# A change to a kernel

A Trainium2 kernel in Tile for eight cores. Each change is traced through the code before it is run; then its result is given, and at the end why.

## The inputs

From the reference program:

~~~python
kernel_name = 'mk_seq_preln_d1_jaxref_r8_76c04f'
_drawn_inputs = setup_float32
def setup_float32(seed: int=0):
    np.random.seed(seed)
    _w = jnp.asarray
    def _L0_attn_setup():
        import jax, jax.numpy as jnp
        import numpy as np
        D_MODEL = 128
        H = 16
        DH = D_MODEL // H
        WIN = 7
        PAD = WIN // 2
        B, L = (2, 512)
        key = jax.random.key(0)
        ks = jax.random.split(key, 12)
        s = lambda k, shape: jax.random.normal(k, shape, dtype=jnp.float32) * 0.02
        return {'x': jax.random.normal(ks[0], (B, L, D_MODEL), dtype=jnp.float32), 'wq': s(ks[1], (D_MODEL, D_MODEL)), 'wk': s(ks[2], (D_MODEL, D_MODEL)), 'wv': s(ks[3], (D_MODEL, D_MODEL)), 'wo': s(ks[4], (D_MODEL, D_MODEL)), 'bo': s(ks[5], (D_MODEL,)), 'cw1': s(ks[6], (H, 32, 1)), 'cb1': s(ks[7], (H, 32)), 'cw2': s(ks[8], (H, 32, 32)), 'cb2': s(ks[9], (H, 32)), 'cw3': s(ks[10], (H, 1, 32)), 'cb3': s(ks[11], (H, 1))}
    _L0_attn_in = _L0_attn_setup()
    def _L0_ffn_setup():
        import jax, jax.numpy as jnp
        import numpy as np
        HIDDEN = 128
        FFN = 512
        NUM_EXPERTS = 8
        TOP_K = 2
        BATCH, SEQ = (2, 256)
        key = jax.random.key(0)
        ks = jax.random.split(key, 6)
        s_h = 1.0 / np.sqrt(HIDDEN)
        s_f = 1.0 / np.sqrt(FFN)
        return {'hidden_states': jax.random.normal(ks[0], (BATCH, SEQ, HIDDEN), jnp.float32), 'gate_w': jax.random.uniform(ks[1], (HIDDEN, NUM_EXPERTS), jnp.float32, -s_h, s_h), 'gate_b': jax.random.uniform(ks[2], (NUM_EXPERTS,), jnp.float32, -s_h, s_h), 'w1': jax.random.uniform(ks[3], (NUM_EXPERTS, HIDDEN, FFN), jnp.float32, -s_h, s_h), 'w3': jax.random.uniform(ks[4], (NUM_EXPERTS, HIDDEN, FFN), jnp.float32, -s_h, s_h), 'w2': jax.random.uniform(ks[5], (NUM_EXPERTS, FFN, HIDDEN), jnp.float32, -s_f, s_f)}
    _L0_ffn_in = _L0_ffn_setup()
    _d = {'L0_attn_x': _L0_attn_in['x'], 'L0_attn_wq': _L0_attn_in['wq'], 'L0_attn_wk': _L0_attn_in['wk'], 'L0_attn_wv': _L0_attn_in['wv'], 'L0_attn_wo': _L0_attn_in['wo'], 'L0_attn_bo': _L0_attn_in['bo'], 'L0_attn_cw1': _L0_attn_in['cw1'], 'L0_attn_cb1': _L0_attn_in['cb1'], 'L0_attn_cw2': _L0_attn_in['cw2'], 'L0_attn_cb2': _L0_attn_in['cb2'], 'L0_attn_cw3': _L0_attn_in['cw3'], 'L0_attn_cb3': _L0_attn_in['cb3'], 'L0_ffn_gate_w': _L0_ffn_in['gate_w'], 'L0_ffn_gate_b': _L0_ffn_in['gate_b'], 'L0_ffn_w1': _L0_ffn_in['w1'], 'L0_ffn_w3': _L0_ffn_in['w3'], 'L0_ffn_w2': _L0_ffn_in['w2']}
    _x0 = _d['L0_attn_x']
    _d['L0_attn_x'] = jax.random.normal(jax.random.fold_in(jax.random.key(0), 1), (4, 1024, 128), dtype=_x0.dtype)
    del _x0
    return _d
def setup_float32(seed=0):
    import zlib
    import numpy as np
    out = dict(_drawn_inputs(seed))
    spreads = {}
    factors = {'L0_attn_wq': 8.0,
     'L0_attn_wk': 8.0,
     'L0_attn_wv': 2.694,
     'L0_attn_cw1': 64.0,
     'L0_attn_cb1': 64.0,
     'L0_attn_cw2': 64.0,
     'L0_attn_cb2': 64.0,
     'L0_attn_cw3': 64.0,
     'L0_ffn_gate_b': 3.245,
     'L0_attn_cb3': 8.0}
    for name, (base, spread) in spreads.items():
        noise = np.random.default_rng([zlib.crc32(name.encode()), seed]).standard_normal(out[name].shape)
        drawn = base * np.exp(spread * noise) if base else spread * noise
        out[name] = jnp.asarray(drawn.astype(out[name].dtype))
    for name, factor in factors.items():
        out[name] = (out[name] * factor).astype(out[name].dtype)
    return out
def setup_inputs():
    return {k: jnp.asarray(v).astype(jnp.bfloat16) for k, v in setup_float32(0).items()}
~~~

## The kernel

This version passes the check below.

~~~python
from concourse import mybir
import concourse.bass as bass
from concourse.ap import AP
from concourse.libnrt import CoreAddress, get_dma_mask_from_physical, logical_to_physical_core_id
F32 = mybir.dt.float32
BF = mybir.dt.bfloat16
U32 = mybir.dt.uint32
ALU = mybir.AluOpType
ACTF = mybir.ActivationFunctionType
AX = mybir.AxisListType
ET = mybir.EngineType
P = 128
D = 128
H = 16
W = 7
T = 512
NE = 8
FF = 512
EPS = 1e-5
def input_shard_spec():
    return {"L0_attn_x": (("core_a", "core_b"), None, None)}
def win(tile_ap, start, n):
    base = tile_ap[:, start:start + n]
    return AP(base.tensor, base.offset, [list(base.ap[0]), [1, W], [1, n]])
def bc(ap, axis, n):
    a = ap.unsqueeze(axis)
    s = list(a.shape)
    s[axis] = n
    return a.to_broadcast(s)
def kernel(tc, ins, outs):
    nc = tc.nc
    out = outs[0]
    I = {k.replace("L0_attn_", "").replace("L0_ffn_", "f_"): v[(slice(None),) * len(v.shape)] for k, v in ins.items()}
    x = I["x"]
    V, S, G, PE, SP = nc.vector, nc.scalar, nc.gpsimd, nc.tensor, nc.sync
    from contextlib import ExitStack
    with ExitStack() as es:
        cst = es.enter_context(tc.sbuf_pool(name="cst", bufs=1))
        wk = es.enter_context(tc.sbuf_pool(name="wk", bufs=2))
        hp = es.enter_context(tc.sbuf_pool(name="hp", bufs=4))
        ps = es.enter_context(tc.tile_pool(name="ps", bufs=1, space=bass.MemoryType.PSUM))
        def sb(shape, dt, name):
            return cst.tile(shape, dt, name=name)
        def bank(b, shape, dt=F32):
            return ps.tile(shape, dt, name="bank%d" % b, tag="bank%d" % b)
        xs = [sb([P, 2, 2, D], BF, "xs%d" % c) for c in range(2)]
        xr = x[0].rearrange("(h c p j) d -> c p h (j d)", h=2, p=P, c=2)
        xh = sb([6, D], BF, "xh")
        wn = sb([P, 4, D], BF, "wn")
        cw2s = sb([P, 4, 32], BF, "cw2s")
        cw1s = sb([P, 4], BF, "cw1s")
        cb1s = sb([P, 4], BF, "cb1s")
        cb2s = sb([P, 4], BF, "cb2s")
        cw3s = sb([P, 4], BF, "cw3s")
        cb3s = sb([1, H], BF, "cb3s")
        bob = sb([1, D], BF, "bob")
        gws = sb([P, NE], BF, "gws")
        gbs = sb([1, NE], BF, "gbs")
        w1s = sb([P, NE, FF], BF, "w1s")
        w3s = sb([P, NE, FF], BF, "w3s")
        w2s = sb([P, NE, 4, D], BF, "w2s")
        for c in range(2):
            SP.dma_start(out=xs[c][:].rearrange("p h j d -> p h (j d)"), in_=xr[c])
        for i, k in enumerate(("wq", "wk")):
            SP.dma_start(out=wn[:, i], in_=I[k][:, :])
        SP.dma_start(out=xh[:], in_=x[0, 509:515, :])
        with nc.allow_non_contiguous_dma(reason="tiny"):
            SP.dma_start(out=cw1s[:], in_=I["cw1"].rearrange("(t h) j o -> (h j) (t o)", h=4))
            SP.dma_start(out=cb1s[:], in_=I["cb1"].rearrange("(t h) j -> (h j) t", h=4))
            SP.dma_start(out=cw2s[:], in_=I["cw2"].rearrange("(t h) j i -> (h j) t i", h=4))
        SP.dma_start(out=wn[:, 2], in_=I["wv"][:, :])
        with nc.allow_non_contiguous_dma(reason="tiny"):
            SP.dma_start(out=cb2s[:], in_=I["cb2"].rearrange("(t h) j -> (h j) t", h=4))
            SP.dma_start(out=cw3s[:], in_=I["cw3"].rearrange("(t h) o i -> (h i) (t o)", h=4))
        SP.dma_start(out=cb3s[:], in_=I["cb3"].rearrange("h o -> o h"))
        SP.dma_start(out=wn[:, 3], in_=I["wo"][:, :])
        SP.dma_start(out=bob[:], in_=I["bo"].unsqueeze(0))
        SP.dma_start(out=gws[:], in_=I["f_gate_w"][:, :])
        SP.dma_start(out=gbs[:], in_=I["f_gate_b"].unsqueeze(0))
        for e0, e1 in ((0, 2), (2, 4), (4, 6), (6, 8)):
            SP.dma_start(out=w1s[:, e0:e1], in_=I["f_w1"][e0:e1].rearrange("e d f -> d e f"))
            SP.dma_start(out=w3s[:, e0:e1], in_=I["f_w3"][e0:e1].rearrange("e d f -> d e f"))
            SP.dma_start(out=w2s[:, e0:e1].rearrange("p e c d -> p e (c d)"),
                         in_=I["f_w2"][e0:e1].rearrange("e (p c) d -> p e (c d)", c=4))
        def stats(dst, src, rows=P):
            st = wk.tile([P, 6], F32, name="lnst", bufs=4)
            V.bn_stats(st[:rows], src)
            V.bn_aggr(dst, st[:rows])
        def rstd(mv, n):
            rs = wk.tile([P, n], F32, name="lnrs%d" % n)
            G.tensor_scalar(rs[:], mv[:, :, 1], EPS, 1.0, ALU.add, ALU.mult)
            G.tensor_tensor(rs[:], rs[:], mhalf[:, 0:n], ALU.pow)
            return rs
        B = {}
        def lnapply(dst, src, mv, rs):
            return V.tensor_scalar(dst, src, mv, rs, ALU.subtract, ALU.mult)
        g1 = sb([P, 4, W], F32, "g1")
        h1c = sb([P, 4, W], BF, "h1c")
        g2 = sb([P, 4, W], F32, "g2")
        h2c = sb([P, 4, W], F32, "h2c")
        warm = sb([P, 1], F32, "warm")
        cw3m = sb([P, 4, 4], BF, "cw3m")
        gm = sb([P, W, 4, 4], BF, "gm")
        cmx = sb([P, H], F32, "cmx")
        cz = sb([P, W, H], F32, "cz")
        csum = sb([P, H], F32, "csum")
        conn2 = sb([P, 2, W, H], BF, "conn2")
        wT = sb([P, 4, D], BF, "wT")
        xnT = sb([P, T + 6], BF, "xnT")
        qT = sb([P, T], BF, "qT")
        kT = sb([P, T + 6], BF, "kT")
        vT = sb([P, T + 6], BF, "vT")
        xnh = sb([6, D], BF, "xnh")
        xn1 = [sb([P, 2, D], BF, "xn1%d" % c) for c in range(2)]
        utri = sb([P, P], BF, "utri")
        io8 = sb([P, NE], F32, "io8")
        iop = sb([P, 1], F32, "iop")
        io1 = sb([P, P, 4], BF, "io1")
        every = sb([P, 8, 2, 2, D], BF, "every")
        cc = es.enter_context(tc.collective(replica_groups=[list(range(8))], shared_outs=[every[:]], sems=2))
        of = out.rearrange("b s d -> (b s) d").rearrange("(r c p j) d -> c p r (j d)", p=P, r=8, c=2)
        def p_xn1(c):
            for j in range(2):
                lnapply(xn1[c][:, j], xs[c][:, bass.ds(B["halfv"], 1), j], mv1[:, 2 * c + j, 0:1], B["rs1", c][:, j:j + 1])
        def p_pt(c, b):
            B["p", c] = bank(b, [P, 2, P], BF)
            for j in range(2):
                PE.transpose(B["p", c][:, j], xn1[c][:, j], idb[:])
        def p_xnT(c, eng):
            eng(xnT[:, 3 + c * 256:3 + (c + 1) * 256].rearrange("d (p j) -> d j p", j=2), B["p", c][:])
        def p_mm(i, c, b):
            o, n = (3 + c * 256, 256) if i == 0 else (c * 259, 259)
            B["m", i, c] = bank(b, [P, n])
            PE.matmul(B["m", i, c][:], lhsT=wT[:, i], rhs=xnT[:, o:o + n], start=True, stop=True)
        def p_ev(i, c, eng):
            o, n = (c * 256, 256) if i == 0 else (c * 259, 259)
            eng((qT, kT, vT)[i][:, o:o + n], B["m", i, c][:])
        def pair(shape, dt, name):
            return [sb(shape, dt, "%s%d" % (name, c)) for c in range(2)]
        prod, ee, u2, fw = pair([P, W, 256], BF, "prod"), pair([P, 2, W, H], BF, "ee"), pair([P, 2, 2, W * H], BF, "u2"), pair([P, 2, W, H], BF, "fw")
        mx, z, den = pair([P, 2, H], F32, "mx"), pair([P, 2, W, H], F32, "z"), pair([P, 2, H], F32, "den")
        fwT, prod2 = pair([W * H, 256], BF, "fwT"), pair([P, W, 256], BF, "prod2")
        x2, xn2, xn2T, mv2 = pair([P, 2, D], F32, "x2"), pair([P, 2, D], BF, "xn2"), pair([P, 256], BF, "xn2T"), pair([P, 2, 2], F32, "mv2")
        m8, i8, oh, sel = pair([P, 2, 8], F32, "m8"), pair([P, 2, 8], U32, "i8"), pair([P, 2, 2, NE], BF, "oh"), pair([P, 2, NE], BF, "sel")
        posm, Gt, wsl = pair([P, 2, NE], BF, "posm"), pair([P, 2, 2, P, 4], BF, "Gt"), pair([P, NE], F32, "wsl")
        dr = [es.enter_context(tc.tile_pool(name="dr%d" % c, bufs=1, space=bass.MemoryType.DRAM)).tile([P, 2 * NE], BF, name="dr%d" % c) for c in range(2)]
        owt = pair([P, 2, 2, NE], F32, "owt")
        dl, th, ww, cw = pair([P, 2], F32, "dl"), pair([P, 2], F32, "th"), pair([P, 2, 2], F32, "ww"), pair([P, 2, NE], BF, "cw")
        xg, ysb, CT, mines = pair([P, NE, P], BF, "xg"), pair([P, NE, P], BF, "ysb"), pair([P, P, 2, NE], BF, "CT"), pair([P, 2, D], BF, "mine")
        def warm_pe(n, b, N=4):
            w_ = bank(b, [P, 4, P])
            for _ in range(n):
                PE.matmul(w_[:, 0:N], lhsT=ones[:], rhs=bc(ones[:], 1, N), start=True, stop=True)
        def s_prod(c, h, eng=V):
            t = c * 256 + h[0]
            n = h[1] - h[0]
            eng.tensor_tensor(prod[c][:, :, h[0]:h[1]], bc(qT[:, t:t + n], 1, W), win(kT, t, n), ALU.mult)
        def s_sc(c, j, b):
            if j == 0:
                B["sc", c] = bank(b, [P, 2, W, H])
            for w in range(W):
                PE.matmul(B["sc", c][:, j, w], lhsT=prod[c][:, w, j * P:(j + 1) * P], rhs=hB[:], start=True, stop=True)
        def s_mx(c):
            V.tensor_reduce(mx[c][:], B["sc", c][:].rearrange("p j w h -> p j h w"), AX.X, ALU.max)
        def s_z(c):
            V.tensor_tensor(z[c][:], B["sc", c][:], bc(mx[c][:], 2, W), ALU.subtract)
        def s_ee(c):
            S.activation(ee[c][:], z[c][:], ACTF.Exp, scale=float(8.0 ** -0.5))
        def s_u2(c):
            V.tensor_tensor(u2[c][:], bc(ee[c][:].rearrange("p j w h -> p j (w h)"), 1, 2), bc(conn2[:].rearrange("p k w h -> p k (w h)"), 2, 2), ALU.mult)
        def s_den(c):
            V.tensor_reduce(den[c][:], u2[c][:, 1].rearrange("p j (w h) -> p j h w", w=W), AX.X, ALU.add)
        def s_rec(c):
            V.reciprocal(den[c][:], den[c][:])
        def s_fw(c):
            V.tensor_tensor(fw[c][:], u2[c][:, 0].rearrange("p j (w h) -> p j w h", w=W), bc(den[c][:], 2, W), ALU.mult)
        def s_pft(c, b):
            B["pft", c] = bank(b, [W * H, 2, P], BF)
            for j in range(2):
                PE.transpose(B["pft", c][:, j], fw[c][:, j].rearrange("p w h -> p (w h)"), idb[:])
        def s_fwT(c):
            S.copy(fwT[c][:], B["pft", c][:].rearrange("q j p -> q (j p)"))
        def s_pa(c, b):
            B["pa", c] = bank(b, [P, 2, D])
            for j in range(2):
                PE.matmul(B["pa", c][:, j], lhsT=idb[:], rhs=xs[c][:, bass.ds(B["halfp"], 1), j], start=(j == 0), stop=False, skip_group_check=True)
                PE.matmul(B["pa", c][:, j], lhsT=ones[0:1, :], rhs=bob[:], start=False, stop=False, skip_group_check=True)
        def s_pf(c, g, b):
            B["pf", c, g] = bank(b, [P, 2, 256])
            for w in range(2 * g, min(2 * g + 2, W)):
                PE.matmul(B["pf", c, g][:, w - 2 * g], lhsT=esel[:, w], rhs=fwT[c][:], start=True, stop=True)
        def s_fx(c, g):
            n = min(2, W - 2 * g)
            fx = hp.tile([P, 2, 256], BF, name="fx")
            S.copy(fx[:, 0:n], B["pf", c, g][:, 0:n])
            B["pf", c, g] = fx
        def s_p2(c, g, eng=V):
            n = min(2, W - 2 * g)
            eng.tensor_tensor(prod2[c][:, 2 * g:2 * g + n], B["pf", c, g][:, 0:n], win(vT, c * 256, 256)[:, 2 * g:2 * g + n], ALU.mult)
        def s_proj(c, g, last=False):
            ws = range(2 * g, min(2 * g + 2, W))
            for w in ws:
                for j in range(2):
                    PE.matmul(B["pa", c][:, j], lhsT=prod2[c][:, w].rearrange("d (p j) -> d j p", j=2)[:, j], rhs=wT[:, 3], start=False, stop=(last and w == ws[-1]), skip_group_check=True)
        def s_stats(c):
            sts = [wk.tile([P, 6], F32, name="lnst", bufs=4) for _ in range(2)]
            for j in range(2):
                V.bn_stats(sts[j][:], B["pa", c][:, j])
            for j in range(2):
                V.bn_aggr(mv2[c][:, j], sts[j][:])
        def s_rstd(c):
            B["rs", c] = rstd(mv2[c], 2)
        def s_apply(c):
            for j in range(2):
                lnapply(xn2[c][:, j], B["pa", c][:, j], mv2[c][:, j, 0:1], B["rs", c][:, j:j + 1])
        def s_x2(c):
            S.copy(x2[c][:], B["pa", c][:])
        def s_pt(c, b):
            B["pt", c] = bank(b, [P, 2, P], BF)
            for j in range(2):
                PE.transpose(B["pt", c][:, j], xn2[c][:, j], idb[:])
        def s_xn2T(c):
            S.copy(xn2T[c][:], B["pt", c][:].rearrange("d j p -> d (j p)"))
        def s_pgb(c, b):
            B["pg", c] = bank(b, [P, 2, NE])
            PE.matmul(B["pg", c][:], lhsT=ones[0:1, :], rhs=bc(gbs[:], 1, 2), start=True, stop=False, skip_group_check=True)
        def s_pg(c):
            for j in range(2):
                PE.matmul(B["pg", c][:, j], lhsT=xn2T[c][:, j * P:(j + 1) * P], rhs=gws[:], start=False, stop=True, skip_group_check=True)
        def s_top(c):
            for j in range(2):
                V.max(m8[c][:, j], B["pg", c][:, j])
            for j in range(2):
                V.max_index(i8[c][:, j], m8[c][:, j], B["pg", c][:, j])
        def s_oh(c):
            V.tensor_tensor(oh[c][:], bc(bc(io8[:], 1, 2), 1, 2), bc(i8[c][:, :, 0:2].rearrange("p j k -> p k j"), 3, NE), ALU.is_equal)
        def s_sel(c):
            V.tensor_tensor(sel[c][:], oh[c][:, 0], oh[c][:, 1], ALU.add)
        def s_pp(c, b):
            pp = B["pp", c] = bank(b, [P, 2, NE])
            for l, j, i in ((utri, 0, 0), (ones, 1, 0), (utri, 1, 1)):
                for k in range(2):
                    PE.matmul(pp[:, j], lhsT=l[:], rhs=oh[c][:, k, i], start=(i == 0 and k == 0), stop=(i == j and k == 1))
        def s_posm(c):
            V.tensor_tensor(posm[c][:], B["pp", c][:], sel[c][:], ALU.mult)
        def s_G(c, q):
            V.tensor_tensor(Gt[c][:, q], bc(io1[:], 1, 2), bc(posm[c][:, :, 4 * q:4 * q + 4], 2, P), ALU.is_equal)
        def s_dl(c):
            G.tensor_tensor(dl[c][:], m8[c][:, :, 0], m8[c][:, :, 1], ALU.subtract)
        def s_th(c):
            S.activation(th[c][:], dl[c][:], ACTF.Tanh, scale=0.5)
        def s_cw(c):
            G.tensor_scalar(ww[c][:, 0], th[c][:], 0.5, 0.5, ALU.mult, ALU.add)
            G.tensor_scalar(ww[c][:, 1], th[c][:], -0.5, 0.5, ALU.mult, ALU.add)
            G.tensor_tensor(owt[c][:], oh[c][:], bc(ww[c][:], 3, NE), ALU.mult)
            G.tensor_tensor(cw[c][:], owt[c][:, 0], owt[c][:, 1], ALU.add)
        def s_bc(c):
            SP.dma_start(out=dr[c][:], in_=posm[c][:].rearrange("p j e -> p (j e)"))
            SP.dma_start(out=CT[c][:].rearrange("s p j e -> s (p j e)"), in_=dr[c][:].rearrange("p x -> (p x)").unsqueeze(0).to_broadcast([P, P * 2 * NE]))
        def s_eq(c):
            V.tensor_scalar(CT[c][:], CT[c][:], iop[:, 0:1], None, ALU.is_equal)
        def s_wsl(c, b):
            B["wsl", c] = bank(b, [P, NE])
            for e in range(NE):
                for j in range(2):
                    PE.matmul(B["wsl", c][:, e:e + 1], lhsT=Gt[c][:, e // 4, j, :, e % 4], rhs=cw[c][:, j, e:e + 1], start=(j == 0), stop=(j == 1))
        def s_wcp(c):
            V.tensor_copy(wsl[c][:], B["wsl", c][:])
        def s_px(c, q, b):
            B["px", c, q] = bank(b, [P, P, 4])
            for j in range(2):
                PE.matmul(B["px", c, q][:], lhsT=xn2[c][:, j], rhs=Gt[c][:, q, j], start=(j == 0), stop=(j == 1))
        def s_G2(c, q, h):
            V.tensor_tensor(Gt[c][:, q, :, :, 2 * h:2 * h + 2], bc(io1[:, :, 0:2], 1, 2), bc(posm[c][:, :, 4 * q + 2 * h:4 * q + 2 * h + 2], 2, P), ALU.is_equal)
        def s_px2(c, q, h, b):
            B["px", c, q, h] = bank(b, [P, P, 2])
            for j in range(2):
                PE.matmul(B["px", c, q, h][:], lhsT=xn2[c][:, j], rhs=Gt[c][:, q, j, :, 2 * h:2 * h + 2], start=(j == 0), stop=(j == 1))
        def s_xg2(c, q, h):
            S.copy(xg[c][:, 4 * q + 2 * h:4 * q + 2 * h + 2], B["px", c, q, h][:].rearrange("d s e -> d e s"))
        def s_xg(c, q):
            S.copy(xg[c][:, 4 * q:4 * q + 4], B["px", c, q][:].rearrange("d s e -> d e s"))
        def m_p1(k):
            c, e = k // NE, k % NE
            p1 = B["p1", k] = bank(k % 2, [P, 4, P])
            for f in range(4):
                PE.matmul(p1[:, f], lhsT=w1s[:, e].rearrange("d (p c) -> d c p", c=4)[:, f], rhs=xg[c][:, e], start=True, stop=True)
        def m_p3(k):
            c, e = k // NE, k % NE
            p3 = B["p3", k] = bank(2 + k % 2, [P, 4, P])
            for f in range(4):
                PE.matmul(p3[:, f], lhsT=w3s[:, e].rearrange("d (p c) -> d c p", c=4)[:, f], rhs=xg[c][:, e], start=True, stop=True)
        def m_s1(k, parts=1):
            B["s1", k] = hp.tile([P, 4, P], BF, name="s1")
            n = 4 // parts
            for f in range(0, 4, n):
                S.activation(B["s1", k][:, f:f + n], B["p1", k][:, f:f + n], ACTF.Silu)
        def m_hh(k, parts=1):
            B["hh", k] = hp.tile([P, 4, P], BF, name="hh")
            n = 4 // parts
            for f in range(0, 4, n):
                V.tensor_tensor(B["hh", k][:, f:f + n], B["s1", k][:, f:f + n], B["p3", k][:, f:f + n], ALU.mult)
        def m_down(k, b):
            c, e = k // NE, k % NE
            if e % 4 == 0 or k >= 14:
                B["ys", k // 4] = bank(b, [P, 4, P])
            for f in range(4):
                PE.matmul(B["ys", k // 4][:, e % 4], lhsT=B["hh", k][:, f], rhs=w2s[:, e, f], start=(f == 0), stop=(f == 3))
        def s_ysb(c, e0, e1):
            for e in range(e0, e1):
                S.activation(ysb[c][:, e], B["ys", 2 * c + e0 // 4][:, e % 4], ACTF.Copy, scale=wsl[c][:, e:e + 1])
        def s_ysg(c, e0, e1):
            S.copy(ysb[c][:, e0:e1], B["ys", 2 * c + e0 // 4][:, e0 % 4:(e1 - 1) % 4 + 1])
            G.tensor_tensor(ysb[c][:, e0:e1], ysb[c][:, e0:e1], bc(wsl[c][:, e0:e1], 2, P), ALU.mult)
        def s_yp(c, b):
            B["yp", c] = bank(b, [P, 2, D])
        def s_scat(c, e0, e1):
            for e in range(e0, e1):
                for j in range(2):
                    PE.matmul(B["yp", c][:, j], lhsT=CT[c][:, :, j, e], rhs=ysb[c][:, e], start=(e == 0 and j == 0), stop=(e == NE - 1), skip_group_check=True)
        def s_mine(c):
            V.tensor_tensor(mines[c][:], B["yp", c][:], x2[c][:], ALU.add)
        ordered = dict(engines={ET.PE, ET.Activation, ET.DVE, ET.Pool})
        def send(c):
            mine = mines[c]
            for arm in tc.SwitchCoreId([ET.Pool, ET.SP], n=128):
                r = arm.logical % 8
                base = arm.logical - r
                dst = logical_to_physical_core_id(base, 0)
                if r == 0:
                    if c == 0:
                        cc.wait_entry_barrier(synchronizes=[every[:]])
                    G.tensor_copy(every[:, 0, c], mine[:])
                    tot = sum(bin(get_dma_mask_from_physical(logical_to_physical_core_id(base + q, 0), dst)).count("1") for q in range(1, 8))
                    cc.wait_inc(cc.sems[c], tot, acquire=[every[:, :, c]])
                    SP.dma_start(out=of[c], in_=every[:, :, c].rearrange("p r j d -> p r (j d)"))
                else:
                    me = logical_to_physical_core_id(arm.logical, 0)
                    pa_ = CoreAddress.from_physical(dst)
                    cc.remote_dma(every[:, r, c], mine[:], remote_sem=cc.sems[c], pid=pa_.pnc, routing_id=pa_.rid,
                                  dma_engine_mask=get_dma_mask_from_physical(me, dst))
        A_, V_ = S.copy, V.tensor_copy
        with tc.manual_schedule(**ordered):
            ones = sb([P, P], BF, "ones")
            V.memset(ones[:], 1.0)
            esel = sb([W * H, W, P], BF, "esel")
            V.memset(esel[:].rearrange("q w d -> q (w d)"), 1.0)
            halfv = B["halfv"] = V.partition_id() % 2
            hmask = sb([6, 2], F32, "hmask")
            V.memset(hmask[:], 1.0)
            G.affine_select(out=hmask[:, 0:1], in_=hmask[:, 0:1], pattern=[[0, 1]], compare_op=ALU.is_ge, fill=0.0, base=-3, channel_multiplier=1)
            G.affine_select(out=hmask[:, 1:2], in_=hmask[:, 1:2], pattern=[[0, 1]], compare_op=ALU.is_ge, fill=0.0, base=2, channel_multiplier=-1)
            idb = sb([P, P], BF, "idb")
            G.affine_select(out=idb[:], in_=ones[:], pattern=[[-1, P]], compare_op=ALU.is_equal, fill=0.0, base=0, channel_multiplier=1)
            posi = sb([P, P], mybir.dt.int32, "posi")
            G.iota(posi[:], pattern=[[1, P]], base=0, channel_multiplier=0)
            hB = sb([P, H], BF, "hB")
            m4 = sb([P, 4], BF, "m4")
            G.affine_select(out=hB[:], in_=ones[:, 0:H], pattern=[[-8, H]], compare_op=ALU.is_ge, fill=0.0, base=0, channel_multiplier=1)
            G.affine_select(out=hB[:], in_=hB[:], pattern=[[8, H]], compare_op=ALU.is_ge, fill=0.0, base=7, channel_multiplier=-1)
            G.affine_select(out=m4[:], in_=ones[:, 0:4], pattern=[[-32, 4]], compare_op=ALU.is_ge, fill=0.0, base=0, channel_multiplier=1)
            G.affine_select(out=m4[:], in_=m4[:], pattern=[[32, 4]], compare_op=ALU.is_ge, fill=0.0, base=31, channel_multiplier=-1)
            tl = sb([P, 1], F32, "tl")
            S.activation(tl[:], ones[:, 0:1], ACTF.Gelu)
            mhalf = sb([P, 5], F32, "mhalf")
            V.memset(mhalf[:], -0.5)
            pos = sb([P, W], F32, "pos")
            hI = sb([6, 6], BF, "hI")
            bd = sb([P, 4, P], BF, "bd")
            V.memset(bd[:].rearrange("p a b -> p (a b)"), 0.0)
            mv1 = sb([P, 5, 2], F32, "mv1")
            V.memset(mv1[:], 1.0)
            V.tensor_scalar(pos[:], posi[:, 0:W], 1.0 / 6.0, None, ALU.mult)
            V.tensor_scalar(hI[:], idb[0:6, 0:6], hmask[:, bass.ds(halfv, 1)], None, ALU.mult)
            warm_pe(9, 4)
            B["halfp"] = PE.partition_id() % 2
            st1 = [wk.tile([P, 6], F32, name="st1", bufs=5) for _ in range(5)]
            for j in range(2):
                V.bn_stats(st1[j][:], xs[0][:, bass.ds(halfv, 1), j])
            for j in range(2):
                V.bn_aggr(mv1[:, j], st1[j][:])
            B["rs1", 0] = rstd(mv1[:, 0:2], 2)
            for j in range(2):
                V.bn_stats(st1[2 + j][:], xs[1][:, bass.ds(halfv, 1), j])
            V.bn_stats(st1[4][0:6], xh[:])
            for j in range(2):
                V.bn_aggr(mv1[:, 2 + j], st1[2 + j][:])
            V.bn_aggr(mv1[0:6, 4], st1[4][0:6])
            B["rs1", 1] = rstd(mv1[:, 2:5], 3)
            G.tensor_tensor(cw3m[:], bc(cw3s[:], 2, 4), bc(m4[:], 1, 4), ALU.mult)
            G.affine_select(out=esel[:].rearrange("q w (h d) -> q w h d", d=8), in_=esel[:].rearrange("q w (h d) -> q w h d", d=8),
                            pattern=[[-16, W], [-1, H], [0, 8]], compare_op=ALU.is_equal, fill=0.0, base=0, channel_multiplier=1)
            pw = bank(5, [P, 3, D], BF)
            for i in range(2):
                PE.transpose(pw[:, i], wn[:, i], idb[:])
            p_xn1(0)
            V.tensor_tensor(g1[:], bc(cw1s[:], 2, W), bc(pos[:], 1, 4), ALU.mult)
            V.tensor_tensor(g1[:], g1[:], bc(cb1s[:], 2, W), ALU.add)
            A_(wT[:, 0:2], pw[:, 0:2])
            S.activation(h1c[:], g1[:], ACTF.Gelu)
            p_pt(0, 2)
            p_xnT(0, A_)
            for h in range(0, 1):
                r = slice(32 * h, 32 * h + 32)
                V.transpose(out=bd[r, :, r], in_=cw2s[r, :, :])
            lnapply(xnh[:], xh[:], mv1[0:6, 4, 0:1], B["rs1", 1][0:6, 2:3])
            pth = bank(0, [P, 6])
            PE.matmul(pth[:], lhsT=xnh[:], rhs=hI[:], start=True, stop=True)
            p_xn1(1)
            for h in range(1, 4):
                r = slice(32 * h, 32 * h + 32)
                V.transpose(out=bd[r, :, r], in_=cw2s[r, :, :])
            A_(xnT[:, 0:3], pth[:, 0:3])
            A_(xnT[:, T + 3:T + 6], pth[:, 3:6])
            p_mm(0, 0, 6)
            p_mm(1, 0, 7)
            p_pt(1, 3)
            warm_pe(1, 4, 2)
            p_ev(0, 0, A_)
            p_xnT(1, A_)
            p_ev(1, 0, V_)
            pc2 = bank(0, [P, 4, W])
            for t in range(4):
                PE.matmul(pc2[:, t], lhsT=bd[:, t], rhs=h1c[:, t], start=True, stop=True)
            V.tensor_tensor(g2[:], pc2[:], bc(cb2s[:], 2, W), ALU.add)
            S.activation(h2c[:], g2[:], ACTF.Gelu)
            p_mm(1, 1, 2)
            p_ev(1, 1, A_)
            p_mm(0, 1, 1)
            warm_pe(2, 4, 2)
            s_prod(0, (0, 128))
            p_ev(0, 1, A_)
            S.activation(warm[:], h2c[:, 0, 0:1], ACTF.Exp)
            pwo = bank(0, [P, 2, D], BF)
            for i in range(2):
                PE.transpose(pwo[:, i], wn[:, 2 + i], idb[:])
            warm_pe(2, 7, 2)
            V.tensor_tensor(gm[:], bc(h2c[:].rearrange("p t w -> p w t"), 3, 4), bc(cw3m[:], 1, W), ALU.mult)
            s_sc(0, 0, 4)
            pc3 = bank(5, [P, W, H])
            PE.matmul(pc3[:], lhsT=ones[:], rhs=gm[:].rearrange("p w t h -> p (w t h)"), start=True, stop=False)
            PE.matmul(pc3[:], lhsT=ones[0:1, :], rhs=bc(cb3s[:], 1, W), start=False, stop=True)
            s_prod(0, (128, 256))
            warm_pe(1, 3, 2)
            s_sc(0, 1, 4)
            warm_pe(4, 3)
            V.tensor_reduce(cmx[:], pc3[:].rearrange("p w h -> p h w"), AX.X, ALU.max)
            V.tensor_tensor(cz[:], pc3[:], bc(cmx[:], 1, W), ALU.subtract)
            s_mx(0)
            S.activation(conn2[:, 0], cz[:], ACTF.Exp)
            A_(wT[:, 2:4], pwo[:])
            s_prod(1, (0, 128), G)
            s_prod(1, (128, 256), G)
            p_mm(2, 0, 3)
            p_mm(2, 1, 6)
            s_pa(0, 7)
            warm_pe(4, 5)
            s_sc(1, 0, 6)
            s_sc(1, 1, 6)
            s_z(0)
            s_ee(0)
            p_ev(2, 0, A_)
            p_ev(2, 1, A_)
            V.tensor_reduce(csum[:], conn2[:, 0].rearrange("p w h -> p h w"), AX.X, ALU.add)
            V.scalar_tensor_tensor(conn2[:, 1], bc(csum[:], 1, W), 1e-9, conn2[:, 0], ALU.mult, ALU.add)
            G.affine_select(out=utri[:], in_=ones[:], pattern=[[1, P]], compare_op=ALU.is_ge, fill=0.0, base=0, channel_multiplier=-1)
            G.tensor_copy(io8[:], posi[:, 0:NE])
            G.iota(iop[:], pattern=[[0, 1]], base=1, channel_multiplier=1, allow_small_or_imprecise_dtypes=True)
            G.iota(io1[:], pattern=[[1, P], [0, 4]], base=1, channel_multiplier=0, allow_small_or_imprecise_dtypes=True)
            s_u2(0)
            s_den(0)
            s_rec(0)
            s_fw(0)
            s_pft(0, 5)
            warm_pe(2, 0, 2)
            s_fwT(0)
            s_mx(1)
            s_z(1)
            s_ee(1)
            for g, b in enumerate((0, 2, 1, 3)):
                s_pf(0, g, b)
            s_fx(0, 1)
            s_p2(0, 0)
            s_p2(0, 3)
            s_fx(0, 2)
            s_p2(0, 1)
            s_proj(0, 0)
            s_proj(0, 3, False)
            s_p2(0, 2)
            s_u2(1)
            s_proj(0, 1)
            s_proj(0, 2, True)
            S.activation(warm[:], ee[1][:, 0, 0, 0:1], ACTF.Silu)
            s_den(1)
            s_rec(1)
            s_pa(1, 6)
            warm_pe(5, 3, 2)
            s_stats(0)
            s_rstd(0)
            s_fw(1)
            s_pft(1, 4)
            s_fwT(1)
            s_pgb(0, 0)
            warm_pe(4, 3, 2)
            s_apply(0)
            s_pt(0, 5)
            s_xn2T(0)
            s_pf(1, 0, 2)
            s_fx(1, 0)
            s_pg(0)
            s_pf(1, 1, 3)
            s_p2(1, 0, G)
            s_fx(1, 1)
            s_p2(1, 1, G)
            s_top(0)
            s_oh(0)
            s_pf(1, 2, 2)
            warm_pe(2, 4, 2)
            s_pf(1, 3, 3)
            s_pp(0, 1)
            s_sel(0)
            s_fx(1, 2)
            s_fx(1, 3)
            s_x2(0)
            s_dl(0)
            warm_pe(3, 0, 2)
            s_posm(0)
            s_bc(0)
            s_G2(0, 0, 0)
            s_px2(0, 0, 0, 4)
            s_xg2(0, 0, 0)
            s_G2(0, 0, 1)
            s_px2(0, 0, 1, 5)
            s_xg2(0, 0, 1)
            s_G(0, 1)
            s_proj(1, 0)
            s_px(0, 1, 7)
            s_p2(1, 2)
            s_p2(1, 3)
            s_proj(1, 1)
            m_p1(0)
            s_proj(1, 2, False)
            s_proj(1, 3, True)
            m_p3(0)
            m_s1(0)
            s_stats(1)
            s_rstd(1)
            m_hh(0)
            for k in range(1, 14):
                m_p1(k)
                if k == 5:
                    s_wsl(0, 6)
                if k == 7:
                    s_px(1, 0, 7)
                if k == 8:
                    s_wsl(1, 7)
                if k == 9:
                    s_px(1, 1, 6)
                if k == 10:
                    s_yp(0, 7)
                    s_scat(0, 0, 4)
                if k == 12:
                    s_scat(0, 4, 8)
                m_p3(k)
                if k == 4:
                    s_xn2T(1)
                    s_pg(1)
                if k == 5:
                    s_pp(1, 7)
                if k >= 2:
                    m_down(k - 2, (4, 5, 4, 5)[(k - 2) // 4])
                if k == 2:
                    s_apply(1)
                if k == 3:
                    s_pgb(1, 5)
                    s_pt(1, 7)
                if k == 4:
                    s_top(1)
                    s_oh(1)
                    s_dl(1)
                if k == 5:
                    s_sel(1)
                    s_posm(1)
                    s_bc(1)
                    s_G(1, 0)
                if k == 6:
                    s_wcp(0)
                if k == 7:
                    s_xg(1, 0)
                    s_G(1, 1)
                if k == 8:
                    s_wcp(1)
                if k == 9:
                    s_eq(0)
                if k == 11:
                    s_xg(1, 1)
                    s_eq(1)
                if k == 13:
                    s_mine(0)
                m_s1(k)
                m_hh(k)
                if k == 1:
                    s_xg(0, 1)
                    s_x2(1)
                    s_th(0)
                    s_cw(0)
                if k == 5:
                    s_th(1)
                    s_cw(1)
                if k == 6:
                    s_ysg(0, 0, 4)
                if k == 10:
                    s_ysg(0, 4, 8)
        send(0)
        with tc.manual_schedule(**ordered):
            for k in range(14, 16):
                m_p1(k)
                m_p3(k)
                m_down(k - 2, 5)
                if k == 14:
                    s_ysg(1, 0, 4)
                m_s1(k, 1 if k < 15 else 2)
                m_hh(k, 1 if k < 15 else 2)
            s_yp(1, 6)
            s_scat(1, 0, 4)
            s_ysb(1, 4, 6)
            m_down(14, 4)
            s_ysb(1, 6, 7)
            m_down(15, 1)
            s_ysb(1, 7, 8)
            s_scat(1, 4, 7)
            s_scat(1, 7, 8)
            s_mine(1)
        send(1)
~~~

## The check

Each version is built for the chip and then run in the instruction-level simulator with its race detector on. The run must end, and the outputs must be finite and agree with the reference within bounds. A version can fail by a data race, a semaphore race, a deadlock, NaN or inf, wrong values, a read of memory that it has not written, or a refusal by the build. The simulator fills memory that was never written with NaN and refuses most reads of bytes that still belong to an earlier tile. Tile gives a tile its slot at its first write; tiles of one tag take their slots in the order in which the code first writes them, while other ready work may be reordered; a deadlock over slots is found when the kernel is built.

## Change 1, to the kernel above

~~~diff
--- before.py
+++ after.py
@@ -242,7 +242,7 @@
                 for k in range(2):
                     PE.matmul(pp[:, j], lhsT=l[:], rhs=oh[c][:, k, i], start=(i == 0 and k == 0), stop=(i == j and k == 1))
         def s_posm(c):
-            V.tensor_tensor(posm[c][:], B["pp", c][:], sel[c][:], ALU.mult)
+            V.scalar_tensor_tensor(posm[c][:], B["pp", c][:], 64.0, sel[c][:], ALU.add, ALU.mult)
         def s_G(c, q):
             V.tensor_tensor(Gt[c][:, q], bc(io1[:], 1, 2), bc(posm[c][:, :, 4 * q:4 * q + 4], 2, P), ALU.is_equal)
         def s_dl(c):
@@ -320,6 +320,50 @@
                     PE.matmul(B["yp", c][:, j], lhsT=CT[c][:, :, j, e], rhs=ysb[c][:, e], start=(e == 0 and j == 0), stop=(e == NE - 1), skip_group_check=True)
         def s_mine(c):
             V.tensor_tensor(mines[c][:], B["yp", c][:], x2[c][:], ALU.add)
+        most = sb([P, 2], F32, "most")
+        flag = sb([P, 1], mybir.dt.int32, "flag")
+        def s_most(c):
+            V.tensor_reduce(most[96:P, c:c + 1], B["pp", c][96:P, 1], AX.X, ALU.max)
+        def s_flag():
+            V.tensor_tensor(flag[96:P], most[96:P, 0:1], most[96:P, 1:2], ALU.max)
+        def overflow(c):
+            pos2, xg2, wsl2 = sb([P, 2, NE], BF, "pos2%d" % c), sb([P, NE, P], BF, "xg2%d" % c), sb([P, NE], F32, "wsl2%d" % c)
+            CT2, ysb2 = sb([P, 2, NE, P], BF, "CT2%d" % c), sb([P, NE, P], BF, "ysb2%d" % c)
+            V.tensor_scalar(pos2[:], posm[c][:], float(P), None, ALU.subtract)
+            for q in range(2):
+                V.tensor_tensor(Gt[c][:, q], bc(io1[:], 1, 2), bc(pos2[:, :, 4 * q:4 * q + 4], 2, P), ALU.is_equal)
+                px = bank(5, [P, P, 4])
+                for j in range(2):
+                    PE.matmul(px[:], lhsT=xn2[c][:, j], rhs=Gt[c][:, q, j], start=(j == 0), stop=(j == 1))
+                S.copy(xg2[:, 4 * q:4 * q + 4], px[:].rearrange("d s e -> d e s"))
+                pct = bank(6, [P, 2, 4, P], BF)
+                for e in range(4):
+                    for j in range(2):
+                        PE.transpose(pct[:, j, e], Gt[c][:, q, j, :, e], idb[:])
+                for j in range(2):
+                    S.copy(CT2[:, j, 4 * q:4 * q + 4], pct[:, j])
+            pw_ = bank(5, [P, NE])
+            for e in range(NE):
+                for j in range(2):
+                    PE.matmul(pw_[:, e:e + 1], lhsT=Gt[c][:, e // 4, j, :, e % 4], rhs=cw[c][:, j, e:e + 1], start=(j == 0), stop=(j == 1))
+            V.tensor_copy(wsl2[:], pw_[:])
+            for e in range(NE):
+                p1, p3 = bank(0, [P, 4, P]), bank(2, [P, 4, P])
+                for p, w in ((p1, w1s), (p3, w3s)):
+                    for f in range(4):
+                        PE.matmul(p[:, f], lhsT=w[:, e].rearrange("d (p c) -> d c p", c=4)[:, f], rhs=xg2[:, e], start=True, stop=True)
+                s1, hh = hp.tile([P, 4, P], BF, name="s1"), hp.tile([P, 4, P], BF, name="hh")
+                S.activation(s1[:], p1[:], ACTF.Silu)
+                V.tensor_tensor(hh[:], s1[:], p3[:], ALU.mult)
+                py = bank(1, [P, P])
+                for f in range(4):
+                    PE.matmul(py[:], lhsT=hh[:, f], rhs=w2s[:, e, f], start=(f == 0), stop=(f == 3))
+                S.activation(ysb2[:, e], py[:], ACTF.Copy, scale=wsl2[:, e:e + 1])
+            yo = bank(6, [P, 2, D])
+            for e in range(NE):
+                for j in range(2):
+                    PE.matmul(yo[:, j], lhsT=CT2[:, j, e], rhs=ysb2[:, e], start=(e == 0 and j == 0), stop=(e == NE - 1), skip_group_check=True)
+            V.tensor_tensor(x2[c][:], x2[c][:], yo[:], ALU.add)
         ordered = dict(engines={ET.PE, ET.Activation, ET.DVE, ET.Pool})
         def send(c):
             mine = mines[c]
@@ -533,6 +577,7 @@
             s_px2(0, 0, 1, 5)
             s_xg2(0, 0, 1)
             s_G(0, 1)
+            s_most(0)
             s_proj(1, 0)
             s_px(0, 1, 7)
             s_p2(1, 2)
@@ -546,7 +591,7 @@
             s_stats(1)
             s_rstd(1)
             m_hh(0)
-            for k in range(1, 14):
+            for k in range(1, 16):
                 m_p1(k)
                 if k == 5:
                     s_wsl(0, 6)
@@ -584,6 +629,8 @@
                     s_bc(1)
                     s_G(1, 0)
                 if k == 6:
+                    s_most(1)
+                    s_flag()
                     s_wcp(0)
                 if k == 7:
                     s_xg(1, 0)
@@ -597,8 +644,10 @@
                     s_eq(1)
                 if k == 13:
                     s_mine(0)
-                m_s1(k)
-                m_hh(k)
+                if k == 14:
+                    s_ysg(1, 0, 4)
+                m_s1(k, 1 if k < 15 else 2)
+                m_hh(k, 1 if k < 15 else 2)
                 if k == 1:
                     s_xg(0, 1)
                     s_x2(1)
@@ -611,16 +660,13 @@
                     s_ysg(0, 0, 4)
                 if k == 10:
                     s_ysg(0, 4, 8)
+            count = nc.values_load(flag[P - 1:P, 0:1], min_val=0, max_val=2 * P, skip_runtime_bounds_check_because="a count of the 256 tokens of a chunk")
+        with tc.If(count > 64):
+            for c in range(2):
+                overflow(c)
+            s_mine(0)
         send(0)
         with tc.manual_schedule(**ordered):
-            for k in range(14, 16):
-                m_p1(k)
-                m_p3(k)
-                m_down(k - 2, 5)
-                if k == 14:
-                    s_ysg(1, 0, 4)
-                m_s1(k, 1 if k < 15 else 2)
-                m_hh(k, 1 if k < 15 else 2)
             s_yp(1, 6)
             s_scat(1, 0, 4)
             s_ysb(1, 4, 6)
~~~

### Trace

1. Hunks in order.
 - `s_posm`: a three-operand op adds 64.0 to `B["pp", c]` before the multiply by `sel`; touches `posm` (bf16).
 - New tiles `most` [P,2] F32 and `flag` [P,1] int32, with `s_most`, `s_flag`.
 - `overflow(c)`: new `cst` tiles `pos2`, `xg2`, `wsl2`, `CT2`, `ysb2`; rewrites `Gt[c]`; PSUM tags bank5, bank6, bank0, bank2, bank1; `hp` tags "s1" and "hh"; updates `x2[c]`.
 - `s_most(0)` after `s_G(0, 1)`; the loop now runs k = 1..15; `s_most(1)` and `s_flag()` at k == 6; `s_ysg(1, 0, 4)` at k == 14; parts argument for k = 15.
 - `values_load` of `flag[P-1:P]`; `tc.If(count > 64)` with both overflows and a second `s_mine(0)`; the loop over k = 14, 15 after `send(0)` is removed.

2. Is the numeric scheme sound? `pp` holds a 1-based rank per expert, so a chosen token has `posm` = 65, 66, and so on, and an unchosen one has 0. `io1` and `iop` hold 1..128, so ranks 1..64 land in slots 65..128 and slots 1..64 are empty columns of zero. Rank 65 gives 129, which matches nothing in the first pass. In `overflow`, `pos2` = `posm` - 128, so rank 65 maps to slot 1 and rank 192 to slot 128; unchosen tokens get -128. The bf16 values are exact up to 256, that is up to rank 192. With 512 choices over 8 experts the mean is 64, so ranks over 192 are improbable here. The arithmetic is a split of each expert's tokens and is consistent.

3. Is the new `s_posm` legal? `scalar_tensor_tensor` has one tensor in PSUM, an immediate and one tensor in SBUF. The Trainium skill's PSUM page allows at most one PSUM tensor input for a VectorE instruction, and this has exactly one. It closes.

4. Does `s_most` read the right live bytes? For c = 0, `s_pp(0, 1)` puts `pp` in bank 1; the next first write of tag bank1 is `m_p1(1)`, which the code writes after `s_most(0)`. For c = 1, `s_pp(1, 7)` at k = 5 uses bank 7; the next bank 7 tile is `s_px(1, 0, 7)` at k = 7, after `s_most(1)` at k = 6. Partition 127 of `pp[:, 1]` is `ones` over chunk half 0 plus the full column of `utri` over half 1, so it is the expert's total. Partitions 96..127 of both columns of `most` are written before `s_flag` reads the same rows, and `flag[127]` lies in the written range.

5. Is the branch taken? The largest of 8 counts summing to 512 is at least 64, and over two chunks and random routing it will be above 64. In any case the body of the If is built whichever way it goes, so its slots have to be found.

6. Which PSUM tiles are live when the If begins? The tail of the loop, by hand:
 - k = 13: `m_down(11, 4)`, index (11)//4 = 2, so bank 4, tile `B["ys", 2]`, e = 3.
 - k = 14: `m_p1(14)` bank 0, `m_p3(14)` bank 2, `m_down(12, (4,5,4,5)[3])` = bank 5. Here e = 4, `e % 4 == 0`, so a new bank5 tile becomes `B["ys", 3]`. `s_ysg(1, 0, 4)` reads `B["ys", 2]` and ends bank 4.
 - k = 15: `m_p1(15)` bank 1, `m_p3(15)` bank 3, `m_down(13, 5)`: e = 5, no new tile, column 1 of the same bank 5 tile.
 
 After the loop `B["ys", 3]` in bank 5 holds the down products of experts 4 and 5 of chunk 1. `B["yp", 0]` holds bank 7.

7. Who reads that bank 5 tile, and when? `s_ysb(1, 4, 6)` does, with `B["ys", 2 * c + e0 // 4]` = `B["ys", 3]`, e % 4 = 0 and 1. It stands in the second `manual_schedule`, after the If and after `send(0)`. At that call the name still means the bank 5 tile, because `m_down(14, 4)`, which renames it to bank 4, comes after. No copy of experts 4 and 5 out of bank 5 occurs before the If.

8. What does `overflow(0)` ask of bank 5? Its first PSUM tile is `px = bank(5, [P, P, 4])`, and the matmul into `px[:]` is its first write. The pool is `bufs=1` and the tag is "bank5", so there is one slot. That slot is released only after all accessors of the previous tile, including `s_ysb(1, 4, 6)`.

9. Can the scheduler escape by moving the reader forward? `s_ysb(1, 4, 6)` is an Activation instruction outside the If, and the If is scheduled as one unit that outside instructions do not enter. In the code it also stands in a later ordered section, after the If and the code that follows it. The scheduler would have to hoist it in front of the If. So `px` waits for a read that stands after the If in the code. If that read is not hoisted, this is a cycle over a slot, visible at build time. Before the change `m_down(12, 5)` ran after `send(0)`, with no bank 5 tile between it and its reader.

10. The remaining PSUM places. Bank 6: last tile `s_px(1, 1, 6)` at k = 9, read by `s_xg(1, 1)` at k = 11, free; `pct` is 2·4·128·2 = 2048 bytes, one bank. Banks 0, 1 and 2: read by `m_s1` and `m_hh` of k = 14 and 15, free. Bank 7: `B["yp", 0]` survives to the second `s_mine(0)`, and no other bank 7 tile comes between. Bank 5 is asked for three times per overflow (two `px`, one `pw_`).

11. Pool `hp`, tag "hh", 4 bufs: `B["hh", 14]` and `B["hh", 15]` are held over the If by `m_down(14, 4)` and `m_down(15, 1)`. Sixteen more "hh" tiles are first written inside. With a free pool two slots rotate; this place is tight but need not fail by itself.

12. The other data: `Gt[c]` is rewritten in the If, after `s_wsl` and `s_px` read it, and dependencies are tracked. `x2[0]` is updated before the second `s_mine(0)`, and `x2[1]` before `s_mine(1)`. New SBUF is about 8 KiB per chunk, far from full.

13. Weighing: the arithmetic, operands and first reads hold. The bank 5 slot may not: in the code a tile written at k = 14 is read only after the If, while the If itself needs that only slot. Such a cycle is independent of data, and precedes any simulation. The forecast is a deadlock over slots, found by the build.

Verdict before the run: it deadlocks (chance of passing: 4 in 100).

### Result

The version deadlocked.

~~~text
concourse.bass_interp.DeadlockException: Deadlock detected!
Tile hh_1097 (needed by I-1029, BassTileConditionalBlock from kernel.py::664) is waiting for a slot of tag 'hh' (without tag= or offset=, a tile's tag is its name) of pool 'hp' (bufs=4); only 2 of that tag's slots are held (by hh_1018, hh_999), but this control-flow block can't start until as many are free as its body uses.
If the tiles on a line above must be live at the same time, raise bufs= for their tag or give some of them another tag.
Core 0, ins I-1499, BassTileSwitchBlock from kernel.py::370 deadlocked waiting for instruction I-1498, InstTensorTensor from kernel.py::322 to complete in instruction I-1499
Core 0, ins I-1679, InstMatmult from kernel.py::320 deadlocked waiting for instruction I-1481, InstMatmult from kernel.py::365 to start in instruction I-1679
Core 0, ins I-1680, InstMatmult from kernel.py::320 deadlocked waiting for instruction I-1481, InstMatmult from kernel.py::365 to start in instruction I-1680
Core 0, ins I-1680, InstMatmult from kernel.py::320 deadlocked waiting for instruction I-1679, InstMatmult from kernel.py::320 to start in instruction I-1680
Core 0, ins I-1681, InstMatmult from kernel.py::320 deadlocked waiting for instruction I-1680, InstMatmult from kernel.py::320 to start in instruction I-1681
Core 0, ins I-1682, InstMatmult from kernel.py::320 deadlocked waiting for instruction I-1681, InstMatmult from 
~~~

## Trying a fix

The message says that `hh_1097`, needed by the If, lacks slots of tag 'hh': `hh_1018` and `hh_999` hold 2 of 4, so the body uses more than 2. The held tiles are `B["hh", 14]` and `B["hh", 15]`: the moved loop end writes them before the If, but `m_down(14, 4)` and `m_down(15, 1)` read them after it. `name="hh"` in `overflow` set this off; step 11 let it pass. The block waits whole for its slots, so the bodies need a tag that nothing holds. Raising `bufs` would enlarge "s1" and "fx" too. The same slip may stand at `bank(5)`: `m_down(12, ...)` fills that one slot, and in the code `s_ysb(1, 4, 6)` reads it after the If. Bank 4 is free once `s_ysg(1, 0, 4)` has read it. The message is cut in its last line.

~~~diff
--- before.py
+++ after.py
@@ -333,5 +333,5 @@
             for q in range(2):
                 V.tensor_tensor(Gt[c][:, q], bc(io1[:], 1, 2), bc(pos2[:, :, 4 * q:4 * q + 4], 2, P), ALU.is_equal)
-                px = bank(5, [P, P, 4])
+                px = bank(4, [P, P, 4])
                 for j in range(2):
                     PE.matmul(px[:], lhsT=xn2[c][:, j], rhs=Gt[c][:, q, j], start=(j == 0), stop=(j == 1))
@@ -343,5 +343,5 @@
                 for j in range(2):
                     S.copy(CT2[:, j, 4 * q:4 * q + 4], pct[:, j])
-            pw_ = bank(5, [P, NE])
+            pw_ = bank(4, [P, NE])
             for e in range(NE):
                 for j in range(2):
@@ -353,5 +353,5 @@
                     for f in range(4):
                         PE.matmul(p[:, f], lhsT=w[:, e].rearrange("d (p c) -> d c p", c=4)[:, f], rhs=xg2[:, e], start=True, stop=True)
-                s1, hh = hp.tile([P, 4, P], BF, name="s1"), hp.tile([P, 4, P], BF, name="hh")
+                s1, hh = hp.tile([P, 4, P], BF, name="s1"), hp.tile([P, 4, P], BF, name="hh2")
                 S.activation(s1[:], p1[:], ACTF.Silu)
                 V.tensor_tensor(hh[:], s1[:], p3[:], ALU.mult)
~~~

Tag "hh2" has four slots that no tile outside the If holds, and all "s1" tiles are read before it. Banks 0, 1, 2, 4 and 6 have had their last reads too; banks 5 and 7 may stay held, but the body takes no new tile in either. The new tag costs 4 KiB per partition, which fits. Left is the risk of a fault that the deadlock hid, in the register load, the conditional body or the overflow arithmetic, none of which has yet run. Chance of passing: 82 in 100.

The patched version passed the check.

The run confirms that the patch cures the fault: the build finds slots for the If, and the outputs pass; the patched version was not run on a chip. It gives up 4 KiB for "hh2" and keeps every part of the change. The move from bank 5 to bank 4 was not tested alone. "Raising `bufs` would enlarge "s1" and "fx" too" holds for the pool's `bufs` only: a tile call takes its own, as `name="lnst", bufs=4` shows.

## Why change 1 failed

The deciding rule comes from the message: a control-flow block "can't start until as many are free as its body uses". Slots are counted before the block starts, so rotation inside it does not help.

In the kernel before the change, "hh" tiles 14 and 15 were written after `send(0)`, and no control-flow block took tiles from `hp`. The same held for bank 5: `m_down(12, 5)` and its reader both stood after `send(0)`.

On a chip. The build stops while the instructions are being ordered, so no program exists and nothing reaches a chip.

The trace in hindsight. The forecast of a deadlock was right, but steps 8, 9 and 13 reached it by bank 5, which the printed message does not name. Steps 6 and 7 hold: in the code that slot's last reader stands after the If. The patched version frees the body of both tags at once, so bank 5 was not run alone.

Step 11 is a false step: "this place is tight but need not fail by itself". Its counts were right, but "With a free pool two slots rotate" leaves out that slots are counted before the block starts.

To carry over. When an If is put in the middle of a software pipeline, list for each tag its body allocates the tiles written before the block and still read in it or after it. Held tiles of a shared tag can keep the block from starting, even when the tag has spare slots, if these are fewer than the body uses.
